# A change to a kernel

A Trainium2 kernel in Tile for eight cores. Each change is traced through the code before it is run; then its result is given, and at the end why.

## The inputs

From the reference program:

~~~python
kernel_name = 'mk_adj_preln_d2_adj_r2_8fb99b'
~~~

The reference program's inputs, by name, type and shape, before any split over the cores:

~~~text
x: bfloat16 [2048, 256]
adj: bfloat16 [2048, 2048]
L0_gnn_W_sa: bfloat16 [256, 256]
L0_gnn_a_sa: bfloat16 [1, 512]
L0_gnn_W_gcnb: bfloat16 [256, 256]
L0_gnn_b_gcnb: bfloat16 [256]
L0_gnn_Wa: bfloat16 [1, 512]
L0_gnn_ba: bfloat16 [1]
L0_gnn_Wb: bfloat16 [1, 512]
L0_gnn_bb: bfloat16 [1]
L1_gnn_weight: bfloat16 [256, 256]
L1_gnn_bias: bfloat16 [256]
L1_gnn_node_w: bfloat16 [256, 1]
L1_gnn_edge_w: bfloat16 [256, 256]
~~~

## The kernel

This version passes the check below.

~~~python
from concourse import mybir
from concourse.masks import make_identity
A = mybir.AluOpType
F = mybir.ActivationFunctionType
E = mybir.EngineType
f32 = mybir.dt.float32
bf = mybir.dt.bfloat16
X = mybir.AxisListType.X
NEG = -9000000000000000.0
def input_shard_spec():
    eight = ("core_a", "core_b", "hbm")
    return {"x": (eight, None), "adj": (eight, None)}
def kernel(tc, ins, outs):
    with tc.manual_schedule(engines={E.PE, E.DVE, E.Activation, E.Pool, E.SP}):
        emit(tc, ins, outs)
def emit(tc, ins, outs):
    nc = tc.nc
    out = outs[0]
    V, S, G, T = nc.vector, nc.scalar, nc.gpsimd, nc.tensor
    sp, ac = nc.sync, nc.scalar
    with tc.sbuf_pool(name="sb", bufs=1) as sb, tc.sbuf_pool(name="wk", bufs=2) as wk, tc.psum_pool(
        name="ps", bufs=1
    ) as ps:
        def bank(b, shape, dt, name):
            return ps.tile(list(shape), dt, name=name, offset=2048 * b)
        def late(dma, after):
            tc.add_manual_dep(
                dma.ins,
                after.ins.name,
                mybir.DependencyInfo(mybir.DependencyClass.Sync, mybir.DependencyReason.DATA),
                reason="keep the DMA engines free for the exchange",
            )
        sra = sb.tile([128, 8, 2], f32, name="sra")
        h0a = [sb.tile([128, 8, 256], bf, name=f"h0a{t}") for t in range(2)]
        hwa = sb.tile([128, 8, 516], bf, name="hwa")
        kTa = [sb.tile([128, 8, 256], bf, name=f"kTa{t}") for t in range(2)]
        supa = [sb.tile([128, 8, 129], f32, name=f"supa{t}") for t in range(2)]
        oa = [sb.tile([128, 8, 256], bf, name=f"oa{t}") for t in range(2)]
        xb = sb.tile([128, 2, 256], bf, name="xb")
        sp.dma_start(out=xb[:], in_=ins["x"][:, :].rearrange("(t p) d -> p t d", p=128))
        Wsa = sb.tile([128, 2, 256], bf, name="Wsa")
        sp.dma_start(out=Wsa[:], in_=ins["L0_gnn_W_sa"][:, :].rearrange("(k p) h -> p k h", p=128))
        rowA = sb.tile([4, 128], bf, name="rowA")
        sp.dma_start(out=rowA[:], in_=ins["L0_gnn_a_sa"][:, :].rearrange("o (r c) -> (o r) c", c=128))
        adj = sb.tile([128, 2, 2048], bf, name="adj")
        adjv = ins["adj"][:, :].rearrange("(t p) j -> p t j", p=128)
        for h in range(2):
            sp.dma_start(out=adj[:, :, h * 1024 : h * 1024 + 1024], in_=adjv[:, :, h * 1024 : h * 1024 + 1024])
        rowB = sb.tile([10, 128], bf, name="rowB")
        sp.dma_start(out=rowB[0:4, :], in_=ins["L0_gnn_Wa"][:, :].rearrange("o (r c) -> (o r) c", c=128))
        sp.dma_start(out=rowB[4:8, :], in_=ins["L0_gnn_Wb"][:, :].rearrange("o (r c) -> (o r) c", c=128))
        sp.dma_start(out=rowB[8:10, :], in_=ins["L1_gnn_node_w"][:, :].rearrange("(r c) o -> (r o) c", c=128))
        brow = sb.tile([128, 258], bf, name="brow")
        G.memset(brow[:], 0.0)
        row0 = sb.tile([128, 128], bf, name="row0")
        G.memset(row0[:], 0.0)
        G.memset(row0[0:1, :], 1.0)
        sp.dma_start(out=brow[0:1, 0:256], in_=ins["L0_gnn_b_gcnb"][:].unsqueeze(0))
        sp.dma_start(out=brow[0:1, 256:257], in_=ins["L0_gnn_ba"][:].unsqueeze(0))
        sp.dma_start(out=brow[0:1, 257:258], in_=ins["L0_gnn_bb"][:].unsqueeze(0))
        half = sb.tile([128, 2], f32, name="half")
        V.memset(half[:], -0.5)
        ones = sb.tile([128, 128], bf, name="ones")
        V.memset(ones[:], 1.0)
        onesf = sb.tile([128, 128], f32, name="onesf")
        V.memset(onesf[:], 1.0)
        tbl = sb.tile([128, 2], f32, name="tbl")
        S.activation(tbl[:], half[:], F.Exp)
        idn = sb.tile([128, 128], bf, name="idn")
        make_identity(nc, idn[:])
        cc_ctx = tc.collective(
            replica_groups=[list(range(8))],
            shared_outs=[t[:] for t in (sra, *h0a, hwa, *kTa, *supa, *oa)],
            sems=10,
        )
        with cc_ctx as cc:
            def bcast(i, dst, src):
                inc = cc.remote_dma_broadcast_einops(dst, src, remote_sem=cc.sems[i], repeat="R p f -> S p R f")
                cc.wait_inc(cc.sems[i], inc, acquire=[dst])
                return cc.last_trigger
            def spin(dst, n):
                for _ in range(n):
                    T.matmul(dst, lhsT=ones[:], rhs=ones[:, 0:1].to_broadcast([128, 512]), start=True, stop=True)
            warm = bank(0, [128, 512], f32, "warm")
            spin(warm[:], 5)
            st = sb.tile([128, 2, 6], f32, name="st")
            mv = sb.tile([128, 2, 2], f32, name="mv")
            ve = sb.tile([128, 2], f32, name="ve")
            r0 = sb.tile([128, 2], f32, name="r0")
            for t in range(2):
                V.bn_stats(st[:, t], xb[:, t])
            for t in range(2):
                V.bn_aggr(mv[:, t], st[:, t])
            V.tensor_scalar(ve[:], mv[:, :, 1], 1e-5, None, A.add)
            G.tensor_tensor(r0[:], ve[:], half[:], A.pow)
            hc = sb.tile([128, 2, 256], f32, name="hc")
            h0 = sb.tile([128, 2, 256], bf, name="h0")
            for t in range(2):
                V.tensor_scalar(hc[:, t], xb[:, t], mv[:, t, 0:1], 0.0, A.subtract, A.max)
            wtp = [bank(1 + 4 * hk, [128, 256], bf, f"wtp{hk}") for hk in range(2)]
            WsT = sb.tile([128, 2, 256], bf, name="WsT")
            for hk in range(2):
                for dk in range(2):
                    T.transpose(wtp[hk][:, dk * 128 : dk * 128 + 128], Wsa[:, dk, hk * 128 : hk * 128 + 128], idn[:])
                S.copy(WsT[:, hk], wtp[hk][:])
            ctp = bank(2, [128, 4], bf, "ctp")
            T.transpose(ctp[:], rowA[:], idn[0:4, 0:4])
            colA = sb.tile([128, 4], bf, name="colA")
            V.tensor_copy(colA[:], ctp[:])
            spin(warm[:], 1)
            wrp = bank(3, [128, 256], f32, "wrp")
            for hk in range(2):
                T.matmul(
                    wrp[:],
                    lhsT=colA[:, 2 + hk : 3 + hk].to_broadcast([128, 128]),
                    rhs=WsT[:, hk],
                    start=hk == 0,
                    stop=hk == 1,
                )
            wlp = bank(6, [128, 2], f32, "wlp")
            for dk in range(2):
                for hk in range(2):
                    T.matmul(
                        wlp[:, dk : dk + 1],
                        lhsT=WsT[:, hk, dk * 128 : dk * 128 + 128],
                        rhs=colA[:, hk : hk + 1],
                        start=hk == 0,
                        stop=hk == 1,
                    )
            adjT = sb.tile([128, 16, 256], bf, name="adjT")
            adp = []
            def adj_tr(q):
                adp.append(bank((4, 1, 6, 7)[q], [128, 4, 256], bf, f"adp{q}"))
                for jj in range(4):
                    J = 2 * (4 * (q // 2) + jj) + q % 2
                    for t in range(2):
                        T.transpose(adp[q][:, jj, t * 128 : t * 128 + 128], adj[:, t, J * 128 : J * 128 + 128], idn[:])
            S.activation(h0[:, 0], hc[:, 0], F.Copy, scale=r0[:, 0:1])
            V.tensor_scalar(h0[:, 1], hc[:, 1], r0[:, 1:2], None, A.mult)
            raw = sb.tile([128, 2], f32, name="raw")
            srm = sb.tile([128, 2], f32, name="srm")
            whi = sb.tile([128, 2], bf, name="whi")
            wlo = sb.tile([128, 2], bf, name="wlo")
            for t in range(2):
                junk = wk.tile([128, 256], f32, name="junk")
                V.tensor_tensor_reduce(junk[:], hc[:, t], wrp[:], 1.0, 0.0, A.mult, A.add, raw[:, t : t + 1])
                if t == 0:
                    V.tensor_copy(whi[:], wlp[:])
            V.tensor_tensor(wlo[:], wlp[:], whi[:], A.subtract)
            V.tensor_tensor(srm[:], raw[:], r0[:], A.mult)
            bcast(0, sra[:], srm[:])
            for t in range(2):
                bcast(1 + t, h0a[t][:], h0[:, t])
            htp = bank(2, [128, 2, 256], bf, "htp")
            for t in (1, 0):
                for k in range(2):
                    T.transpose(htp[:, k, t * 128 : t * 128 + 128], h0[:, t, k * 128 : k * 128 + 128], idn[:])
            hT = sb.tile([128, 2, 256], bf, name="hT")
            S.copy(hT[:], htp[:])
            adj_tr(0)
            slp = bank(5, [128, 256], f32, "slp")
            n = 0
            for k in range(2):
                for w in (whi, wlo):
                    T.matmul(slp[:], lhsT=w[:, k : k + 1].to_broadcast([128, 128]), rhs=hT[:, k], start=n == 0, stop=n == 3)
                    n += 1
            bjo = sb.tile([128, 2], f32, name="bjo")
            S.activation(bjo[:], srm[:], F.Exp, scale=-0.01)
            slb = sb.tile([128, 256], f32, name="slb")
            S.copy(slb[:], slp[:])
            V.tensor_copy(adjT[:, 0:4], adp[0][:])
            adj_tr(1)
            ctb = bank(0, [128, 10], bf, "ctb")
            colB = sb.tile([128, 10], bf, name="colB")
            T.transpose(ctb[:], rowB[:], idn[0:10, 0:10])
            hwp = bank(3, [128, 2, 256], f32, "hwp")
            for t in range(2):
                for k in range(2):
                    T.matmul(hwp[:, t], lhsT=hT[:, k, t * 128 : t * 128 + 128], rhs=Wsa[:, k], start=k == 0, stop=k == 1)
            slc = bank(4, [128, 2], f32, "slc")
            for t in range(2):
                n = 0
                for k in range(2):
                    for w in (whi, wlo):
                        T.matmul(
                            slc[:, t : t + 1],
                            lhsT=hT[:, k, t * 128 : t * 128 + 128],
                            rhs=w[:, k : k + 1],
                            start=n == 0,
                            stop=n == 3,
                        )
                        n += 1
            adj_tr(2)
            adj_tr(3)
            hw = sb.tile([128, 2, 258], bf, name="hw")
            for c in range(2):
                G.tensor_copy(hw[:, :, 256 + c], bjo[:])
            S.copy(adjT[:, 4:8], adp[1][:])
            S.copy(colB[:], ctb[:])
            for t in range(2):
                mark = S.activation(hw[:, t, 0:256], hwp[:, t], F.Copy, scale=bjo[:, t : t + 1])
            epb = sb.tile([128, 2], f32, name="epb")
            S.activation(epb[:], slc[:], F.Exp, scale=0.01)
            hwv = hwa[:].rearrange("p r (t f) -> p r t f", t=2)
            Wgx = sb.tile([128, 2, 258], bf, name="Wgx")
            late(sp.dma_start(out=Wgx[:, :, 0:256], in_=ins["L0_gnn_W_gcnb"][:, :].rearrange("(k p) h -> p k h", p=128)), mark)
            Ew = sb.tile([128, 2, 256], bf, name="Ew")
            sp.dma_start(out=Ew[:], in_=ins["L1_gnn_edge_w"][:, :].rearrange("(k p) h -> p k h", p=128))
            Wt = sb.tile([128, 2, 256], bf, name="Wt")
            sp.dma_start(out=Wt[:], in_=ins["L1_gnn_weight"][:, :].rearrange("(k p) h -> p k h", p=128))
            biasb = sb.tile([128, 256], bf, name="biasb")
            sp.dma_start(out=biasb[:], in_=ins["L1_gnn_bias"][:].partition_broadcast(128))
            ET = sb.tile([128, 16, 256], bf, name="ET")
            BIG = 1.0e9
            nms, zts = [], []
            def nm_g(g):
                nm = wk.tile([128, 4, 256], bf, name="nm")
                V.tensor_scalar(nm[:], adjT[:, g * 4 : g * 4 + 4], 0.0, BIG, A.is_equal, A.mult)
                nms.append(nm)
                zts.append(wk.tile([128, 4, 256], f32, name="zt", bufs=3))
            def sr_col(g, jj):
                return sra[:, 4 * (g // 2) + jj, g % 2 : g % 2 + 1]
            def z_g(g, lo, hi):
                for jj in range(lo, hi):
                    V.scalar_tensor_tensor(zts[g][:, jj], slb[:], sr_col(g, jj), nms[g][:, jj], A.add, A.max)
            zps = {}
            def z_pool_a(g, jj):
                zps[g] = wk.tile([128, 256], f32, name="zp")
                G.tensor_scalar(zps[g][:], slb[:], sr_col(g, jj), 0.0, A.add, A.max)
            def z_pool_b(g, jj):
                G.tensor_tensor(zts[g][:, jj], zps[g][:], nms[g][:, jj], A.add)
            def exp_g(g):
                S.activation(ET[:, g * 4 : g * 4 + 4], zts[g][:], F.Exp, scale=-0.99)
            agg = bank(0, [128, 512], f32, "agg")
            def t_mm(g):
                t = g % 2
                for rr in range(4):
                    r = 4 * (g // 2) + rr
                    for k in range(2):
                        T.matmul(
                            agg[:, k * 256 : k * 256 + 256],
                            lhsT=h0a[t][:, r, k * 128 : k * 128 + 128],
                            rhs=adjT[:, g * 4 + rr],
                            start=g == 0 and rr == 0 and k == 0,
                            stop=g == 3 and rr == 3 and k == 1,
                        )
            xbps = []
            def xb_bias(t):
                xbp = bank((2, 5)[t], [128, 258], f32, f"xbp{t}")
                xbps.append(xbp)
                T.matmul(xbp[:], lhsT=row0[:], rhs=brow[:], start=True, stop=False)
                for k in range(2):
                    T.matmul(
                        xbp[:, 256:258],
                        lhsT=hT[:, k, t * 128 : t * 128 + 128],
                        rhs=colB[:, 2 + k : 7 + k : 4],
                        start=False,
                        stop=False,
                    )
            nm_g(0)
            z_pool_a(1, 3)
            bcast(3, hwa[:], hw[:].rearrange("p t f -> p (t f)"))
            z_g(0, 0, 4)
            xb_bias(0)
            xb_bias(1)
            t_mm(0)
            nm_g(1)
            z_pool_b(1, 3)
            z_pool_a(2, 3)
            S.copy(adjT[:, 8:12], adp[2][:])
            exp_g(0)
            S.copy(adjT[:, 12:16], adp[3][:])
            z_g(1, 0, 3)
            t_mm(1)
            nm_g(2)
            z_pool_b(2, 3)
            z_pool_a(3, 3)
            exp_g(1)
            z_g(2, 0, 3)
            t_mm(2)
            nm_g(3)
            z_pool_b(3, 3)
            exp_g(2)
            z_g(3, 0, 3)
            t_mm(3)
            V.tensor_scalar(epb[:], epb[:], 1e-5, None, A.mult)
            TT = sb.tile([128, 2, 256], bf, name="TT")
            S.copy(TT[:], agg[:].rearrange("p (k i) -> p k i", k=2))
            exp_g(3)
            for k in range(2):
                V.tensor_copy(Wgx[:, k, 256:258], colB[:, k : 5 + k : 4])
            nmask = sb.tile([128, 2, 2048], bf, name="nmask")
            V.tensor_scalar(nmask[:, 0], adj[:, 0], 0.0, -NEG, A.is_le, A.mult)
            xh = sb.tile([128, 2, 256], f32, name="xh")
            V.tensor_scalar(xh[:], xb[:], 0.5, None, A.add)
            xa = [bank((1, 4)[t], [128, 257], f32, f"xa{t}") for t in range(2)]
            def u_mm(ti, lo, hi):
                for Q in range(lo, hi):
                    q = Q // 4
                    r, tj = 4 * (q // 2) + Q % 4, q % 2
                    T.matmul(
                        xa[ti][:],
                        lhsT=ET[:, Q, ti * 128 : ti * 128 + 128],
                        rhs=hwv[:, r, tj, 0:257],
                        start=Q == 0,
                        stop=Q == 15,
                    )
            atts, xbss, cas = [], [], []
            def xb_mm(t):
                for k in range(2):
                    T.matmul(xbps[t][:], lhsT=TT[:, k, t * 128 : t * 128 + 128], rhs=Wgx[:, k], start=False, stop=k == 1)
            u_mm(0, 0, 12)
            xb_mm(0)
            xb_mm(1)
            u_mm(0, 12, 16)
            for t in range(2):
                att = sb.tile([128, 2], f32, name=f"att{t}")
                S.activation(att[:], xbps[t][:, 256:258], F.Tanh, scale=0.5)
                atts.append(att)
            def xbs_t(t):
                att = atts[t]
                V.tensor_scalar(att[:], att[:], 0.5, 0.5, A.mult, A.add)
                xbs = sb.tile([128, 256], f32, name=f"xbs{t}")
                V.tensor_scalar(xbs[:], xbps[t][:, 0:256], att[:, 1:2], None, A.mult)
                xbss.append(xbs)
            u_mm(1, 0, 16)
            etp = bank(6, [128, 2, 256], bf, "etp")
            for hk in range(2):
                for dk in range(2):
                    T.transpose(etp[:, hk, dk * 128 : dk * 128 + 128], Ew[:, dk, hk * 128 : hk * 128 + 128], idn[:])
            EwT = sb.tile([128, 2, 256], bf, name="EwT")
            M = sb.tile([128, 2, 256], bf, name="M")
            mps = bank(7, [128, 512], f32, "mps")
            def m_mm():
                for dk in range(2):
                    for hk in range(2):
                        T.matmul(
                            mps[:, dk * 256 : dk * 256 + 256],
                            lhsT=EwT[:, hk, dk * 128 : dk * 128 + 128],
                            rhs=EwT[:, hk],
                            start=hk == 0,
                            stop=hk == 1,
                        )
            x1 = sb.tile([128, 2, 256], f32, name="x1")
            x1b = sb.tile([128, 2, 256], f32, name="x1b")
            h1 = sb.tile([128, 2, 256], bf, name="h1")
            h1T = sb.tile([128, 2, 2, 128], bf, name="h1T")
            gT = sb.tile([128, 2, 2, 128], bf, name="gT")
            sup = [sb.tile([128, 129], f32, name=f"sup{t}") for t in range(2)]
            y = sb.tile([128, 2, 256], f32, name="y")
            th = sb.tile([128, 2, 256], f32, name="th")
            st1 = sb.tile([128, 2, 6], f32, name="st1")
            mv1 = sb.tile([128, 2, 2], f32, name="mv1")
            ve1 = sb.tile([128, 2], f32, name="ve1")
            r1 = sb.tile([128, 2], f32, name="r1")
            c1 = sb.tile([128, 2, 256], f32, name="c1")
            ca = sb.tile([128, 2, 2], f32, name="ca")
            def tail_y(t):
                V.scalar_tensor_tensor(y[:, t], xa[t][:, 0:256], ca[:, t, 1:2], xbss[t][:], A.mult, A.add)
                S.activation(th[:, t], y[:, t], F.Tanh, scale=0.5)
            def tail_x(t):
                V.scalar_tensor_tensor(x1[:, t], th[:, t], 0.5, xh[:, t], A.mult, A.add)
            def tail_b(t):
                V.bn_stats(st1[:, t], x1[:, t])
            def tail_a(t):
                V.bn_aggr(mv1[:, t], st1[:, t])
            def tail_v(t):
                V.tensor_scalar(ve1[:, t : t + 1], mv1[:, t, 1:2], 1e-5, None, A.add)
                G.tensor_tensor(r1[:, t : t + 1], ve1[:, t : t + 1], half[:, 0:1], A.pow)
            def tail_m(t):
                V.tensor_scalar(c1[:, t], x1[:, t], mv1[:, t, 0:1], 0.0, A.subtract, A.max)
            def tail_h(t):
                V.tensor_scalar(h1[:, t], c1[:, t], r1[:, t : t + 1], None, A.mult)
                h1p = bank((0, 1)[t], [128, 2, 128], bf, f"h1p{t}")
                for k in range(2):
                    T.transpose(h1p[:, k], h1[:, t, k * 128 : k * 128 + 128], idn[:])
                return h1p
            def tail_t(t, h1p):
                V.tensor_copy(h1T[:, t], h1p[:])
                bcast(4 + t, kTa[t][:], h1T[:, t].rearrange("p k i -> p (k i)"))
            def tail_c(t, i):
                if i == 0:
                    V.tensor_tensor(ca[:, t, 0:1], xa[t][:, 256:257], epb[:, t : t + 1], A.add)
                elif i == 1:
                    V.reciprocal(ca[:, t, 0:1], ca[:, t, 0:1])
                else:
                    V.tensor_tensor(ca[:, t, 1:2], ca[:, t, 0:1], atts[t][:, 0:1], A.mult)
            def tail_g(t):
                gp = bank((3, 4)[t], [128, 2, 128], f32, f"gp{t}")
                for dk in range(2):
                    for k in range(2):
                        T.matmul(gp[:, dk], lhsT=M[:, k, dk * 128 : dk * 128 + 128], rhs=h1T[:, t, k], start=k == 0, stop=k == 1)
                S.activation(gT[:, t], gp[:], F.Copy, scale=-1.0)
            def tail_s(t):
                sup_p = bank(6 + t, [128, 257], f32, f"supp{t}")
                for k in range(2):
                    T.matmul(sup_p[:, 0:256], lhsT=h1T[:, t, k], rhs=Wt[:, k], start=k == 0, stop=k == 1)
                for k in range(2):
                    T.matmul(sup_p[:, 256:257], lhsT=h1T[:, t, k], rhs=colB[:, 8 + k : 9 + k], start=k == 0, stop=k == 1)
                S.copy(sup[t][:, 0:128].bitcast(bf), sup_p[:, 0:256])
                S.copy(sup[t][:, 128:129], sup_p[:, 256:257])
            xbs_t(0)
            for i in range(3):
                tail_c(0, i)
            tail_y(0)
            xbs_t(1)
            S.copy(EwT[:], etp[:])
            tail_x(0)
            idle = bank(2, [128, 512], f32, "idle")
            spin(idle[:], 3)
            m_mm()
            spin(idle[:], 1)
            tail_b(0)
            tail_c(1, 0)
            tail_a(0)
            tail_c(1, 1)
            tail_v(0)
            tail_c(1, 2)
            tail_m(0)
            tail_y(1)
            S.copy(M[:], mps[:].rearrange("p (k d) -> p k d", k=2))
            hp0 = tail_h(0)
            tail_x(1)
            tail_t(0, hp0)
            tail_b(1)
            tail_a(1)
            tail_v(1)
            tail_m(1)
            tail_g(0)
            tail_s(0)
            spin(idle[:], 2)
            V.tensor_scalar(nmask[:, 1], adj[:, 1], 0.0, -NEG, A.is_le, A.mult)
            mx = sb.tile([128, 2, 2], f32, name="mx")
            sm = sb.tile([128, 2, 3], f32, name="sm")
            na = sb.tile([128, 2], f32, name="na")
            eps, ems, Ps, pts, PTs = {}, {}, {}, {}, {}
            o_ps = {}
            def l1_e(t, c, part=range(4)):
                if part[0] == 0:
                    eps[t, c] = bank((4, 0)[t], [128, 2, 512], f32, f"ep{t}{c}")
                for i in part:
                    q, k = divmod(i, 2)
                    T.matmul(
                        eps[t, c][:, q],
                        lhsT=gT[:, t, k],
                        rhs=kTa[c][:, q * 4 : q * 4 + 4, k * 128 : k * 128 + 128],
                        start=k == 0,
                        stop=k == 1,
                    )
            def l1_max(t, c):
                em = wk.tile([128, 1024], f32, name="em")
                mk = nmask[:, t].rearrange("p (r u i) -> p r u i", u=2, i=128)[:, :, c]
                V.tensor_tensor_reduce(
                    em[:].rearrange("p (r i) -> p r i", i=128),
                    eps[t, c][:].rearrange("p q (r i) -> p (q r) i", i=128),
                    mk,
                    1.0,
                    3.0e38,
                    A.add,
                    A.min,
                    mx[:, t, c : c + 1],
                )
                ems[t, c] = em
            def l1_exp(t, c, i=0, pieces=1):
                if i == 0:
                    Ps[t, c] = wk.tile([128, 1024], bf, name="P")
                w = 1024 // pieces
                S.activation(
                    Ps[t, c][:, i * w : i * w + w],
                    ems[t, c][:, i * w : i * w + w],
                    F.Exp,
                    scale=-1.0,
                    bias=mx[:, t, c : c + 1],
                    accum_out=sm[:, t, c + i : c + i + 1],
                )
            def l1_tr(t, c, lo=0, hi=8):
                if lo == 0:
                    pts[t, c] = bank(2 + t, [128, 8, 128], bf, f"pt{t}{c}")
                for r in range(lo, hi):
                    T.transpose(pts[t, c][:, r], Ps[t, c][:, r * 128 : r * 128 + 128], idn[:])
            def l1_pt(t, c):
                PT = wk.tile([128, 8, 128], bf, name="PT")
                aT = adjT[:].rearrange("p (h u r) i -> p u h r i", h=2, u=2)[:, c, :, :, t * 128 : t * 128 + 128]
                V.tensor_tensor(
                    PT[:].rearrange("p (h r) i -> p h r i", h=2),
                    pts[t, c][:].rearrange("p (h r) i -> p h r i", h=2),
                    aT,
                    A.mult,
                )
                PTs[t, c] = [PT[:, r] for r in range(8)]
            def l1_last(t, c):
                PTs[t, c] = []
                for h in range(2):
                    pt = bank((3, 4)[h], [128, 4, 128], bf, f"ptl{h}")
                    for r in range(4):
                        T.transpose(pt[:, r], Ps[t, c][:, h * 512 + r * 128 : h * 512 + r * 128 + 128], idn[:])
                    PT = sb.tile([128, 4, 128], bf, name=f"PTl{h}")
                    V.tensor_tensor(PT[:], pt[:], adjT[:, h * 8 + c * 4 : h * 8 + c * 4 + 4, t * 128 : t * 128 + 128], A.mult)
                    PTs[t, c] += [PT[:, r] for r in range(4)]
            def l1_av(t, c):
                o_ps[t, c] = bank({(0, 0): 6, (1, 0): 7, (0, 1): 5, (1, 1): 1}[t, c], [128, 256], f32, f"ops{t}{c}")
                sv = supa[c][:, :, 0:128].bitcast(bf)
                for r in range(8):
                    T.matmul(o_ps[t, c][:], lhsT=PTs[t, c][r], rhs=sv[:, r], start=r == 0, stop=r == 7)
            lg = sb.tile([128, 2, 8], f32, name="lg")
            lm = sb.tile([128, 1], f32, name="lm")
            gm = sb.tile([1, 1], f32, name="gm")
            ngm = sb.tile([128, 1], f32, name="ngm")
            le = sb.tile([128, 16], f32, name="le")
            ls = sb.tile([128, 1], f32, name="ls")
            oe = sb.tile([128, 2], f32, name="oe")
            lr = sb.tile([128, 1], f32, name="lr")
            idf = sb.tile([128, 128], f32, name="idf")
            G.tensor_copy(idf[:], idn[:])
            wsm = sb.tile([128, 2, 6], f32, name="wsm")
            def wsl(t):
                return (wsm[:, t, a:b] for a, b in ((0, 1), (1, 3), (3, 5), (5, 6)))
            def l1_w0(t):
                m, w, ws, den = wsl(t)
                V.tensor_tensor(m, mx[:, t, 0:1], mx[:, t, 1:2], A.min)
                S.activation(w, mx[:, t], F.Exp, scale=-1.0, bias=m)
            def l1_w1(t):
                m, w, ws, den = wsl(t)
                if t == 1:
                    V.tensor_tensor(sm[:, t, 1:2], sm[:, t, 1:2], sm[:, t, 2:3], A.add)
                V.tensor_tensor(ws, w, sm[:, t, 0:2], A.mult)
            def l1_w2(t):
                m, w, ws, den = wsl(t)
                V.tensor_tensor(den, ws[:, 0:1], ws[:, 1:2], A.add)
            def l1_w3(t):
                m, w, ws, den = wsl(t)
                V.reciprocal(den, den)
            def l1_n(t):
                m, w, ws, den = wsl(t)
                V.tensor_scalar(w, w, den, na[:, t : t + 1], A.mult, A.mult)
            accs = {}
            def l1_acc(t):
                w = wsm[:, t, 1:3]
                accs[t] = wk.tile([128, 256], f32, name="acc")
                V.scalar_tensor_tensor(accs[t][:], o_ps[t, 0][:], w[:, 0:1], x1b[:, t], A.mult, A.add)
            def l1_out(t):
                w = wsm[:, t, 1:3]
                ob = wk.tile([128, 256], bf, name="ob")
                V.scalar_tensor_tensor(ob[:], o_ps[t, 1][:], w[:, 1:2], accs[t][:], A.mult, A.add)
                ov = out[:, :].rearrange("(r u p) d -> p r u d", r=8, u=2)
                bcast(8 + t, oa[t][:], ob[:])
                sp.dma_start(out=ov[:, :, t], in_=oa[t][:])
            hp1 = tail_h(1)
            tail_t(1, hp1)
            spin(idle[:], 1)
            tail_g(1)
            tail_s(1)
            spin(idle[:], 1)
            l1_e(0, 0)
            bcast(6, supa[0][:], sup[0][:])
            bcast(7, supa[1][:], sup[1][:])
            for t in range(2):
                G.tensor_tensor(x1b[:, t], x1[:, t], biasb[:], A.add)
            l1_max(0, 0)
            l1_exp(0, 0)
            l1_e(1, 0)
            l1_max(1, 0)
            l1_exp(1, 0)
            l1_e(0, 1)
            l1_max(0, 1)
            l1_exp(0, 1)
            l1_tr(0, 0)
            l1_pt(0, 0)
            l1_e(1, 1)
            l1_tr(1, 0)
            for t in range(2):
                V.tensor_copy(lg[:, t], supa[t][:, :, 128])
            V.reduce_max(lm[:], lg[:].rearrange("p t r -> p (t r)"), X)
            l1_max(1, 1)
            l1_exp(1, 1, 0, 2)
            lmp = bank(4, [1, 128], f32, "lmp")
            l1_tr(0, 1)
            T.transpose(lmp[:], lm[:], idf[:])
            l1_av(0, 0)
            l1_pt(0, 1)
            V.tensor_reduce(gm[:], lmp[:], X, A.max, negate=True)
            gmp = bank(0, [128, 1], f32, "gmp")
            l1_pt(1, 0)
            T.matmul(gmp[:], lhsT=onesf[0:1, :], rhs=gm[:], start=True, stop=True)
            l1_av(0, 1)
            l1_w0(0)
            V.tensor_copy(ngm[:], gmp[:])
            S.activation(le[:], lg[:].rearrange("p t r -> p (t r)"), F.Exp, bias=ngm[:], accum_out=ls[:])
            l1_w0(1)
            for t in range(2):
                S.activation(oe[:, t : t + 1], sup[t][:, 128:129], F.Exp, bias=ngm[:])
            l1_exp(1, 1, 1, 2)
            lsp = bank(0, [128, 1], f32, "lsp")
            T.matmul(lsp[:], lhsT=onesf[:], rhs=ls[:], start=True, stop=True)
            l1_w1(0)
            V.reciprocal(lr[:], lsp[:])
            l1_w2(0)
            V.tensor_scalar(na[:], oe[:], lr[:], None, A.mult)
            l1_w3(0)
            l1_last(1, 1)
            l1_n(0)
            l1_av(1, 0)
            l1_av(1, 1)
            l1_acc(0)
            l1_w1(1)
            l1_out(0)
            l1_w2(1)
            l1_w3(1)
            l1_n(1)
            l1_acc(1)
            l1_out(1)
~~~

## The check

Each version is built for the chip and then run in the instruction-level simulator with its race detector on. The run must end, and the outputs must be finite and agree with the reference within bounds. A version can fail by a data race, a semaphore race, a deadlock, NaN or inf, wrong values, a read of memory that it has not written, or a refusal by the build. The simulator fills memory that was never written with NaN and refuses most reads of bytes that still belong to an earlier tile. Tile gives a tile its slot at its first write; tiles of one tag take their slots in the order in which the code first writes them, while other ready work may be reordered; a deadlock over slots is found when the kernel is built.

## Change 1, to the kernel above

~~~diff
--- before.py
+++ after.py
@@ -32,7 +32,7 @@
             )
         sra = sb.tile([128, 8, 2], f32, name="sra")
         h0a = [sb.tile([128, 8, 256], bf, name=f"h0a{t}") for t in range(2)]
-        hwa = sb.tile([128, 8, 516], bf, name="hwa")
+        hwa = [sb.tile([128, 8, 258], bf, name=f"hwa{t}") for t in range(2)]
         kTa = [sb.tile([128, 8, 256], bf, name=f"kTa{t}") for t in range(2)]
         supa = [sb.tile([128, 8, 129], f32, name=f"supa{t}") for t in range(2)]
         oa = [sb.tile([128, 8, 256], bf, name=f"oa{t}") for t in range(2)]
@@ -70,8 +70,8 @@
         make_identity(nc, idn[:])
         cc_ctx = tc.collective(
             replica_groups=[list(range(8))],
-            shared_outs=[t[:] for t in (sra, *h0a, hwa, *kTa, *supa, *oa)],
-            sems=10,
+            shared_outs=[t[:] for t in (sra, *h0a, *hwa, *kTa, *supa, *oa)],
+            sems=11,
         )
         with cc_ctx as cc:
             def bcast(i, dst, src):
@@ -132,7 +132,7 @@
             def adj_tr(q):
                 adp.append(bank((4, 1, 6, 7)[q], [128, 4, 256], bf, f"adp{q}"))
                 for jj in range(4):
-                    J = 2 * (4 * (q // 2) + jj) + q % 2
+                    J = 2 * (4 * (q % 2) + jj) + q // 2
                     for t in range(2):
                         T.transpose(adp[q][:, jj, t * 128 : t * 128 + 128], adj[:, t, J * 128 : J * 128 + 128], idn[:])
             S.activation(h0[:, 0], hc[:, 0], F.Copy, scale=r0[:, 0:1])
@@ -169,14 +169,14 @@
             slb = sb.tile([128, 256], f32, name="slb")
             S.copy(slb[:], slp[:])
             V.tensor_copy(adjT[:, 0:4], adp[0][:])
+            hwp = bank(3, [128, 2, 256], f32, "hwp")
+            for t in range(2):
+                for k in range(2):
+                    T.matmul(hwp[:, t], lhsT=hT[:, k, t * 128 : t * 128 + 128], rhs=Wsa[:, k], start=k == 0, stop=k == 1)
             adj_tr(1)
             ctb = bank(0, [128, 10], bf, "ctb")
             colB = sb.tile([128, 10], bf, name="colB")
             T.transpose(ctb[:], rowB[:], idn[0:10, 0:10])
-            hwp = bank(3, [128, 2, 256], f32, "hwp")
-            for t in range(2):
-                for k in range(2):
-                    T.matmul(hwp[:, t], lhsT=hT[:, k, t * 128 : t * 128 + 128], rhs=Wsa[:, k], start=k == 0, stop=k == 1)
             slc = bank(4, [128, 2], f32, "slc")
             for t in range(2):
                 n = 0
@@ -195,13 +195,12 @@
             hw = sb.tile([128, 2, 258], bf, name="hw")
             for c in range(2):
                 G.tensor_copy(hw[:, :, 256 + c], bjo[:])
+            for t in range(2):
+                mark = S.activation(hw[:, t, 0:256], hwp[:, t], F.Copy, scale=bjo[:, t : t + 1])
+            S.copy(colB[:], ctb[:])
             S.copy(adjT[:, 4:8], adp[1][:])
-            S.copy(colB[:], ctb[:])
-            for t in range(2):
-                mark = S.activation(hw[:, t, 0:256], hwp[:, t], F.Copy, scale=bjo[:, t : t + 1])
             epb = sb.tile([128, 2], f32, name="epb")
             S.activation(epb[:], slc[:], F.Exp, scale=0.01)
-            hwv = hwa[:].rearrange("p r (t f) -> p r t f", t=2)
             Wgx = sb.tile([128, 2, 258], bf, name="Wgx")
             late(sp.dma_start(out=Wgx[:, :, 0:256], in_=ins["L0_gnn_W_gcnb"][:, :].rearrange("(k p) h -> p k h", p=128)), mark)
             Ew = sb.tile([128, 2, 256], bf, name="Ew")
@@ -219,7 +218,7 @@
                 nms.append(nm)
                 zts.append(wk.tile([128, 4, 256], f32, name="zt", bufs=3))
             def sr_col(g, jj):
-                return sra[:, 4 * (g // 2) + jj, g % 2 : g % 2 + 1]
+                return sra[:, 4 * (g % 2) + jj, g // 2 : g // 2 + 1]
             def z_g(g, lo, hi):
                 for jj in range(lo, hi):
                     V.scalar_tensor_tensor(zts[g][:, jj], slb[:], sr_col(g, jj), nms[g][:, jj], A.add, A.max)
@@ -229,21 +228,25 @@
                 G.tensor_scalar(zps[g][:], slb[:], sr_col(g, jj), 0.0, A.add, A.max)
             def z_pool_b(g, jj):
                 G.tensor_tensor(zts[g][:, jj], zps[g][:], nms[g][:, jj], A.add)
-            def exp_g(g):
-                S.activation(ET[:, g * 4 : g * 4 + 4], zts[g][:], F.Exp, scale=-0.99)
-            agg = bank(0, [128, 512], f32, "agg")
-            def t_mm(g):
-                t = g % 2
+            def exp_g(g, lo=0, hi=4):
+                S.activation(ET[:, g * 4 + lo : g * 4 + hi], zts[g][:, lo:hi], F.Exp, scale=-0.99)
+            agg = [None, None]
+            TT = sb.tile([128, 2, 256], bf, name="TT")
+            def t_mm(ti, g):
+                t = g // 2
+                if g == 0:
+                    agg[ti] = bank((0, 3)[ti], [128, 2, 128], f32, f"agg{ti}")
                 for rr in range(4):
-                    r = 4 * (g // 2) + rr
                     for k in range(2):
                         T.matmul(
-                            agg[:, k * 256 : k * 256 + 256],
-                            lhsT=h0a[t][:, r, k * 128 : k * 128 + 128],
-                            rhs=adjT[:, g * 4 + rr],
+                            agg[ti][:, k],
+                            lhsT=h0a[t][:, 4 * (g % 2) + rr, k * 128 : k * 128 + 128],
+                            rhs=adjT[:, g * 4 + rr, ti * 128 : ti * 128 + 128],
                             start=g == 0 and rr == 0 and k == 0,
                             stop=g == 3 and rr == 3 and k == 1,
                         )
+            def t_ev(ti):
+                S.copy(TT[:, :, ti * 128 : ti * 128 + 128], agg[ti][:])
             xbps = []
             def xb_bias(t):
                 xbp = bank((2, 5)[t], [128, 258], f32, f"xbp{t}")
@@ -257,73 +260,86 @@
                         start=False,
                         stop=False,
                     )
+            xa = [None, None]
+            def u_mm(ti, g):
+                if g == 0:
+                    xa[ti] = bank((1, 4)[ti], [128, 257], f32, f"xa{ti}")
+                for rr in range(4):
+                    T.matmul(
+                        xa[ti][:],
+                        lhsT=ET[:, g * 4 + rr, ti * 128 : ti * 128 + 128],
+                        rhs=hwa[g // 2][:, 4 * (g % 2) + rr, 0:257],
+                        start=g == 0 and rr == 0,
+                        stop=g == 3 and rr == 3,
+                    )
+            def xb_mm(t):
+                for k in range(2):
+                    T.matmul(xbps[t][:], lhsT=TT[:, k, t * 128 : t * 128 + 128], rhs=Wgx[:, k], start=False, stop=k == 1)
+            atts, xbss = [], []
+            def att_t(t):
+                att = sb.tile([128, 2], f32, name=f"att{t}")
+                S.activation(att[:], xbps[t][:, 256:258], F.Tanh, scale=0.5)
+                atts.append(att)
             nm_g(0)
             z_pool_a(1, 3)
-            bcast(3, hwa[:], hw[:].rearrange("p t f -> p (t f)"))
-            z_g(0, 0, 4)
+            for t in range(2):
+                bcast(3 + 7 * t, hwa[t][:], hw[:, t])
+            z_g(0, 0, 3)
+            nm_g(1)
+            z_g(0, 3, 4)
             xb_bias(0)
             xb_bias(1)
-            t_mm(0)
-            nm_g(1)
+            t_mm(0, 0)
+            t_mm(0, 1)
             z_pool_b(1, 3)
             z_pool_a(2, 3)
             S.copy(adjT[:, 8:12], adp[2][:])
             exp_g(0)
             S.copy(adjT[:, 12:16], adp[3][:])
-            z_g(1, 0, 3)
-            t_mm(1)
+            z_g(1, 0, 2)
             nm_g(2)
+            z_g(1, 2, 3)
+            t_mm(1, 0)
+            t_mm(1, 1)
             z_pool_b(2, 3)
             z_pool_a(3, 3)
             exp_g(1)
-            z_g(2, 0, 3)
-            t_mm(2)
+            z_g(2, 0, 2)
             nm_g(3)
+            z_g(2, 2, 3)
+            t_mm(0, 2)
+            t_mm(0, 3)
             z_pool_b(3, 3)
             exp_g(2)
             z_g(3, 0, 3)
-            t_mm(3)
+            t_ev(0)
+            u_mm(0, 0)
+            u_mm(0, 1)
+            exp_g(3, 0, 2)
+            exp_g(3, 2, 4)
             V.tensor_scalar(epb[:], epb[:], 1e-5, None, A.mult)
-            TT = sb.tile([128, 2, 256], bf, name="TT")
-            S.copy(TT[:], agg[:].rearrange("p (k i) -> p k i", k=2))
-            exp_g(3)
             for k in range(2):
                 V.tensor_copy(Wgx[:, k, 256:258], colB[:, k : 5 + k : 4])
             nmask = sb.tile([128, 2, 2048], bf, name="nmask")
             V.tensor_scalar(nmask[:, 0], adj[:, 0], 0.0, -NEG, A.is_le, A.mult)
             xh = sb.tile([128, 2, 256], f32, name="xh")
             V.tensor_scalar(xh[:], xb[:], 0.5, None, A.add)
-            xa = [bank((1, 4)[t], [128, 257], f32, f"xa{t}") for t in range(2)]
-            def u_mm(ti, lo, hi):
-                for Q in range(lo, hi):
-                    q = Q // 4
-                    r, tj = 4 * (q // 2) + Q % 4, q % 2
-                    T.matmul(
-                        xa[ti][:],
-                        lhsT=ET[:, Q, ti * 128 : ti * 128 + 128],
-                        rhs=hwv[:, r, tj, 0:257],
-                        start=Q == 0,
-                        stop=Q == 15,
-                    )
-            atts, xbss, cas = [], [], []
-            def xb_mm(t):
-                for k in range(2):
-                    T.matmul(xbps[t][:], lhsT=TT[:, k, t * 128 : t * 128 + 128], rhs=Wgx[:, k], start=False, stop=k == 1)
-            u_mm(0, 0, 12)
+            t_mm(1, 2)
+            u_mm(0, 2)
             xb_mm(0)
+            t_mm(1, 3)
+            u_mm(0, 3)
+            att_t(0)
+            t_ev(1)
+            for g in range(4):
+                u_mm(1, g)
             xb_mm(1)
-            u_mm(0, 12, 16)
-            for t in range(2):
-                att = sb.tile([128, 2], f32, name=f"att{t}")
-                S.activation(att[:], xbps[t][:, 256:258], F.Tanh, scale=0.5)
-                atts.append(att)
             def xbs_t(t):
                 att = atts[t]
                 V.tensor_scalar(att[:], att[:], 0.5, 0.5, A.mult, A.add)
                 xbs = sb.tile([128, 256], f32, name=f"xbs{t}")
                 V.tensor_scalar(xbs[:], xbps[t][:, 0:256], att[:, 1:2], None, A.mult)
                 xbss.append(xbs)
-            u_mm(1, 0, 16)
             etp = bank(6, [128, 2, 256], bf, "etp")
             for hk in range(2):
                 for dk in range(2):
@@ -399,11 +415,12 @@
                     T.matmul(sup_p[:, 256:257], lhsT=h1T[:, t, k], rhs=colB[:, 8 + k : 9 + k], start=k == 0, stop=k == 1)
                 S.copy(sup[t][:, 0:128].bitcast(bf), sup_p[:, 0:256])
                 S.copy(sup[t][:, 128:129], sup_p[:, 256:257])
+                S.copy(lgo[:, t : t + 1], sup_p[:, 256:257])
+            lgo = sb.tile([128, 2], f32, name="lgo")
             xbs_t(0)
             for i in range(3):
                 tail_c(0, i)
             tail_y(0)
-            xbs_t(1)
             S.copy(EwT[:], etp[:])
             tail_x(0)
             idle = bank(2, [128, 512], f32, "idle")
@@ -411,17 +428,18 @@
             m_mm()
             spin(idle[:], 1)
             tail_b(0)
-            tail_c(1, 0)
             tail_a(0)
-            tail_c(1, 1)
             tail_v(0)
-            tail_c(1, 2)
             tail_m(0)
+            att_t(1)
+            xbs_t(1)
+            hp0 = tail_h(0)
+            for i in range(3):
+                tail_c(1, i)
+            tail_t(0, hp0)
             tail_y(1)
             S.copy(M[:], mps[:].rearrange("p (k d) -> p k d", k=2))
-            hp0 = tail_h(0)
             tail_x(1)
-            tail_t(0, hp0)
             tail_b(1)
             tail_a(1)
             tail_v(1)
@@ -431,7 +449,8 @@
             spin(idle[:], 2)
             V.tensor_scalar(nmask[:, 1], adj[:, 1], 0.0, -NEG, A.is_le, A.mult)
             mx = sb.tile([128, 2, 2], f32, name="mx")
-            sm = sb.tile([128, 2, 3], f32, name="sm")
+            sm = sb.tile([128, 2, 2], f32, name="sm")
+            sm2 = sb.tile([128, 1], f32, name="sm2")
             na = sb.tile([128, 2], f32, name="na")
             eps, ems, Ps, pts, PTs = {}, {}, {}, {}, {}
             o_ps = {}
@@ -448,7 +467,7 @@
                         stop=k == 1,
                     )
             def l1_max(t, c):
-                em = wk.tile([128, 1024], f32, name="em")
+                em = wk.tile([128, 1024], f32, name="em", bufs=4)
                 mk = nmask[:, t].rearrange("p (r u i) -> p r u i", u=2, i=128)[:, :, c]
                 V.tensor_tensor_reduce(
                     em[:].rearrange("p (r i) -> p r i", i=128),
@@ -463,7 +482,7 @@
                 ems[t, c] = em
             def l1_exp(t, c, i=0, pieces=1):
                 if i == 0:
-                    Ps[t, c] = wk.tile([128, 1024], bf, name="P")
+                    Ps[t, c] = wk.tile([128, 1024], bf, name="P", bufs=4)
                 w = 1024 // pieces
                 S.activation(
                     Ps[t, c][:, i * w : i * w + w],
@@ -471,7 +490,7 @@
                     F.Exp,
                     scale=-1.0,
                     bias=mx[:, t, c : c + 1],
-                    accum_out=sm[:, t, c + i : c + i + 1],
+                    accum_out=sm2[:] if i else sm[:, t, c : c + 1],
                 )
             def l1_tr(t, c, lo=0, hi=8):
                 if lo == 0:
@@ -479,14 +498,8 @@
                 for r in range(lo, hi):
                     T.transpose(pts[t, c][:, r], Ps[t, c][:, r * 128 : r * 128 + 128], idn[:])
             def l1_pt(t, c):
-                PT = wk.tile([128, 8, 128], bf, name="PT")
-                aT = adjT[:].rearrange("p (h u r) i -> p u h r i", h=2, u=2)[:, c, :, :, t * 128 : t * 128 + 128]
-                V.tensor_tensor(
-                    PT[:].rearrange("p (h r) i -> p h r i", h=2),
-                    pts[t, c][:].rearrange("p (h r) i -> p h r i", h=2),
-                    aT,
-                    A.mult,
-                )
+                PT = wk.tile([128, 8, 128], bf, name="PT", bufs=4)
+                V.tensor_tensor(PT[:], pts[t, c][:], adjT[:, c * 8 : c * 8 + 8, t * 128 : t * 128 + 128], A.mult)
                 PTs[t, c] = [PT[:, r] for r in range(8)]
             def l1_last(t, c):
                 PTs[t, c] = []
@@ -495,12 +508,14 @@
                     for r in range(4):
                         T.transpose(pt[:, r], Ps[t, c][:, h * 512 + r * 128 : h * 512 + r * 128 + 128], idn[:])
                     PT = sb.tile([128, 4, 128], bf, name=f"PTl{h}")
-                    V.tensor_tensor(PT[:], pt[:], adjT[:, h * 8 + c * 4 : h * 8 + c * 4 + 4, t * 128 : t * 128 + 128], A.mult)
+                    V.tensor_tensor(PT[:], pt[:], adjT[:, c * 8 + h * 4 : c * 8 + h * 4 + 4, t * 128 : t * 128 + 128], A.mult)
                     PTs[t, c] += [PT[:, r] for r in range(4)]
-            def l1_av(t, c):
-                o_ps[t, c] = bank({(0, 0): 6, (1, 0): 7, (0, 1): 5, (1, 1): 1}[t, c], [128, 256], f32, f"ops{t}{c}")
+                    yield
+            def l1_av(t, c, lo=0, hi=8):
+                if lo == 0:
+                    o_ps[t, c] = bank({(0, 0): 6, (1, 0): 7, (0, 1): 5, (1, 1): 1}[t, c], [128, 256], f32, f"ops{t}{c}")
                 sv = supa[c][:, :, 0:128].bitcast(bf)
-                for r in range(8):
+                for r in range(lo, hi):
                     T.matmul(o_ps[t, c][:], lhsT=PTs[t, c][r], rhs=sv[:, r], start=r == 0, stop=r == 7)
             lg = sb.tile([128, 2, 8], f32, name="lg")
             lm = sb.tile([128, 1], f32, name="lm")
@@ -512,34 +527,20 @@
             lr = sb.tile([128, 1], f32, name="lr")
             idf = sb.tile([128, 128], f32, name="idf")
             G.tensor_copy(idf[:], idn[:])
-            wsm = sb.tile([128, 2, 6], f32, name="wsm")
-            def wsl(t):
-                return (wsm[:, t, a:b] for a, b in ((0, 1), (1, 3), (3, 5), (5, 6)))
-            def l1_w0(t):
-                m, w, ws, den = wsl(t)
-                V.tensor_tensor(m, mx[:, t, 0:1], mx[:, t, 1:2], A.min)
-                S.activation(w, mx[:, t], F.Exp, scale=-1.0, bias=m)
-            def l1_w1(t):
-                m, w, ws, den = wsl(t)
-                if t == 1:
-                    V.tensor_tensor(sm[:, t, 1:2], sm[:, t, 1:2], sm[:, t, 2:3], A.add)
-                V.tensor_tensor(ws, w, sm[:, t, 0:2], A.mult)
-            def l1_w2(t):
-                m, w, ws, den = wsl(t)
-                V.tensor_tensor(den, ws[:, 0:1], ws[:, 1:2], A.add)
-            def l1_w3(t):
-                m, w, ws, den = wsl(t)
-                V.reciprocal(den, den)
-            def l1_n(t):
-                m, w, ws, den = wsl(t)
-                V.tensor_scalar(w, w, den, na[:, t : t + 1], A.mult, A.mult)
+            mm = sb.tile([128, 2], f32, name="mm")
+            dm = sb.tile([128, 2, 2], f32, name="dm")
+            wm = sb.tile([128, 2, 2], f32, name="wm")
+            wsu = sb.tile([128, 2, 2], f32, name="wsu")
+            den = sb.tile([128, 2], f32, name="den")
+            rdn = sb.tile([128, 2], f32, name="rdn")
+            wf = sb.tile([128, 2, 2], f32, name="wf")
             accs = {}
             def l1_acc(t):
-                w = wsm[:, t, 1:3]
+                w = wf[:, t]
                 accs[t] = wk.tile([128, 256], f32, name="acc")
                 V.scalar_tensor_tensor(accs[t][:], o_ps[t, 0][:], w[:, 0:1], x1b[:, t], A.mult, A.add)
             def l1_out(t):
-                w = wsm[:, t, 1:3]
+                w = wf[:, t]
                 ob = wk.tile([128, 256], bf, name="ob")
                 V.scalar_tensor_tensor(ob[:], o_ps[t, 1][:], w[:, 1:2], accs[t][:], A.mult, A.add)
                 ov = out[:, :].rearrange("(r u p) d -> p r u d", r=8, u=2)
@@ -573,39 +574,40 @@
             V.reduce_max(lm[:], lg[:].rearrange("p t r -> p (t r)"), X)
             l1_max(1, 1)
             l1_exp(1, 1, 0, 2)
+            l1_exp(1, 1, 1, 2)
             lmp = bank(4, [1, 128], f32, "lmp")
-            l1_tr(0, 1)
             T.transpose(lmp[:], lm[:], idf[:])
             l1_av(0, 0)
+            V.tensor_reduce(gm[:], lmp[:], X, A.max, negate=True)
+            l1_tr(0, 1)
+            l1_pt(1, 0)
+            gmp = bank(0, [128, 1], f32, "gmp")
+            T.matmul(gmp[:], lhsT=onesf[0:1, :], rhs=gm[:], start=True, stop=True)
+            V.tensor_tensor(mm[:], mx[:, :, 0], mx[:, :, 1], A.min)
             l1_pt(0, 1)
-            V.tensor_reduce(gm[:], lmp[:], X, A.max, negate=True)
-            gmp = bank(0, [128, 1], f32, "gmp")
-            l1_pt(1, 0)
-            T.matmul(gmp[:], lhsT=onesf[0:1, :], rhs=gm[:], start=True, stop=True)
-            l1_av(0, 1)
-            l1_w0(0)
+            V.tensor_tensor(dm[:], mx[:], mm[:].unsqueeze(2).to_broadcast([128, 2, 2]), A.subtract)
+            S.activation(wm[:], dm[:], F.Exp, scale=-1.0)
             V.tensor_copy(ngm[:], gmp[:])
             S.activation(le[:], lg[:].rearrange("p t r -> p (t r)"), F.Exp, bias=ngm[:], accum_out=ls[:])
-            l1_w0(1)
-            for t in range(2):
-                S.activation(oe[:, t : t + 1], sup[t][:, 128:129], F.Exp, bias=ngm[:])
-            l1_exp(1, 1, 1, 2)
+            S.activation(oe[:], lgo[:], F.Exp, bias=ngm[:])
+            last = l1_last(1, 1)
+            next(last)
+            l1_av(1, 0)
+            next(last)
             lsp = bank(0, [128, 1], f32, "lsp")
             T.matmul(lsp[:], lhsT=onesf[:], rhs=ls[:], start=True, stop=True)
-            l1_w1(0)
+            l1_av(0, 1)
+            l1_av(1, 1)
+            V.tensor_tensor(sm[:, 1, 1:2], sm[:, 1, 1:2], sm2[:], A.add)
             V.reciprocal(lr[:], lsp[:])
-            l1_w2(0)
-            V.tensor_scalar(na[:], oe[:], lr[:], None, A.mult)
-            l1_w3(0)
-            l1_last(1, 1)
-            l1_n(0)
-            l1_av(1, 0)
-            l1_av(1, 1)
+            V.tensor_tensor(wsu[:], wm[:], sm[:], A.mult)
+            V.tensor_tensor(den[:], wsu[:, :, 0], wsu[:, :, 1], A.add)
+            V.reciprocal(den[:], den[:])
+            V.tensor_tensor(rdn[:], den[:], oe[:], A.mult)
+            V.scalar_tensor_tensor(
+                wf[:], wm[:], lr[:], rdn[:].unsqueeze(2).to_broadcast([128, 2, 2]), A.mult, A.mult
+            )
             l1_acc(0)
-            l1_w1(1)
+            l1_acc(1)
             l1_out(0)
-            l1_w2(1)
-            l1_w3(1)
-            l1_n(1)
-            l1_acc(1)
             l1_out(1)
~~~

### Trace

1. Hunks in order.
 - `hwa` becomes two [128, 8, 258] tiles; `shared_outs` lists both and `sems` goes from 10 to 11.
 - `adj_tr` and `sr_col` swap `q % 2` with `q // 2`.
 - `hwp` (bank 3) moves ahead of `adj_tr(1)`; the ACT copies are reordered.
 - `exp_g` takes a range; `agg` splits into banks 0 and 3; `t_mm`, `t_ev`, `u_mm`, `xb_mm` and `att_t` are interleaved.
 - The `nm_g` and `z_g` calls interleave (tags `nm`, `zt`, `zp`).
 - `lgo` is added, and row tile 1's attention moves later.
 - `sm` shrinks and `sm2` appears; `em`, `P` and `PT` get `bufs=4`.
 - `l1_pt` and `l1_last` re-index `adjT`; `l1_last` becomes a generator, and `l1_av` takes a range.
 - The softmax combine is rewritten with `mm, dm, wm, wsu, den, rdn, wf`.

2. Do all users agree on the new `adjT` order? For q=0, `J = 2 * (4 * (q % 2) + jj) + q // 2` gives 0,2,4,6; q=1 gives 8,10,12,14; q=2 gives 1,3,5,7; q=3 gives 9 to 15 odd. With J = 2r+t, slot 4q+jj equals 8t+r. `sr_col(2, 3)` reads `sra[:, 3, 1:2]`, and slot 11 is t=1, r=3. `t_mm` uses `h0a[g // 2][:, 4*(g%2)+rr]`, and `u_mm` uses `hwa[g // 2]` with the same row. `l1_pt` reads `adjT[:, c * 8 : c * 8 + 8]`, r=0..7 for t=c; `l1_last` reads `c * 8 + h * 4`. All agree, and no use of the old order is left.

3. Does the split exchange collide on a semaphore? `bcast(3 + 7 * t, hwa[t][:], hw[:, t])` uses 3 and 10. Others use 0, 1, 2, 4, 5, 6, 7, 8 and 9, so eleven indices are each used once. Source and destination have the form of `bcast(1 + t, h0a[t][:], h0[:, t])`. The source columns 0:256 come from ACT and 256:258 from Pool, both earlier in the code, and `hw` is never rewritten. Each destination is its own tile, read first in `u_mm`, after the acquire.

4. Is `hwp` legal in bank 3 earlier? Its predecessor `wrp` is last read by `tensor_tensor_reduce`, above. ACT then runs the `hw` activations, the `colB` copy and the `adjT[:, 4:8]` copy; their producers on PE precede and need none of those results. `mark` is still set before `late`.

5. Slots of `nm` (2). DVE order: nm0, z0(0..2), nm1, z0(3), z1(0,1), nm2, z1(2), z2(0,1), nm3, z2(2), z3. nm2 takes nm0's slot, whose last reader z0(3) is ahead. nm3 takes nm1's: readers z1(2), ahead on DVE, and `z_pool_b(1, 3)` on Pool, which needs only nm1 and `zps[1]`. No cycle.
 `zt` (3): zts[3] is first written by `z_pool_b(3, 3)` and takes zts[0]'s slot after `exp_g(0)`, which needs only z_g(0). `zps[3]` needs zps[1], consumed by `z_pool_b(1, 3)` earlier on Pool.

6. Are masks read before the transposed data exist? nm_g(1) follows `S.copy(adjT[:, 4:8]...)`. nm_g(2) and nm_g(3) follow the copies of 8:12 and 12:16. ACT runs 8:12, exp_g(0), 12:16; exp_g(0) waits on DVE's z0(3), which sits ahead of nm_g(2). This closes without a loop.

7. PSUM accumulation in `agg`. Bank 0 held `ctb`, read by the colB copy; bank 3 held `hwp`, read by the `hw` activations; both reads precede. The Trainium skill says a start clears the whole bank's written bits per quadrant, and a later non-start matmul overwrites where they are clear. In `agg[ti]` only g=0, rr=0, k=0 starts. Its column block k=1 first meets clear bits, overwrites, then adds. Groups 0 and 1 sit in different banks, so interleaving cannot clear one with the other. `xa` starts once per tile in bank 1 (after adp1) and bank 4 (after slc, read by `epb`).

8. `xb_mm(0)` needs `TT[:, k, 0:128]` from `t_ev(0)`, and `Wgx` columns 256:258 from `V.tensor_copy`, both earlier. `xb_mm(1)` follows `t_ev(1)`, which follows `t_mm(1, 3)`. ACT order exp2, t_ev(0), exp3a, exp3b, att0, t_ev(1) waits only for PE work that precedes each. PE's `u_mm(0, 3)` waits for exp3b, queued before att0.

9. Is `atts[1]` used too early? `att_t(1)` and `xbs_t(1)` run before `tail_c(1, i)` and `tail_y(1)`, so the in-place rescale precedes `atts[t][:, 0:1]`. `idle` (bank 2) follows xbp0's readers `att_t(0)` and `xbs_t(0)`. Bank 5 holds xbp1 until `l1_e(0, 0)`, well after `xbs_t(1)`. `h1p0` in bank 0 follows `t_ev(0)`; `gp0` in bank 3 follows `t_ev(1)`. M is copied before `tail_g(0)`.

10. `lgo` is bound after `tail_s` is defined, but before its first call; `tail_s(0)` and `tail_s(1)` fill both columns before `S.activation(oe[:], lgo[:], ...)`.

11. The end's banks. `lmp` (4) follows `l1_max(0, 1)`. `pt01` (2) follows `l1_pt(0, 0)`. `gmp` (0) follows `l1_max(1, 1)`. First `next(last)`: ptl0 in bank 3 follows `l1_pt(1, 0)`, moved ahead. Second: ptl1 in bank 4 follows the `gm` reduction of lmp. `lsp` (0) follows the `ngm` copy. ops01 (5) and ops11 (1) follow the last maxima. Two `next` calls fill `PTs[1, 1]` with eight entries, since each `+=` is ahead of its `yield`; `l1_av(1, 1)` comes after both.

12. In-order cycle at the end? PE: lmp, av00, tr01, gmp, ptl0, av10, ptl1, lsp. DVE: gm, pt10, mm, pt01, dm, ngm, PTl0, PTl1. PE's gmp needs gm; DVE's pt01 needs tr01, before gmp; ngm needs gmp. ACT has both halves of exp(1,1) ahead of wm and le. lsp needs `ls`, from le, which needs ngm. Every edge points forward.

13. Values. `dm = mx - mm`, `wm = exp(-dm)` equals the old exp(m - mx). `sm2` takes the second half and is added into `sm[:, 1, 1:2]` before `wsu`; `sm`'s four entries each have a writer. `wf = wm * lr * (oe / den)` equals the old product. `wf` is written before `l1_acc`. Broadcast inputs are zero-step SBUF reads, and the per-partition scalar `lr` is [128, 1] f32. `na` is left with no access at all, so no unwritten read comes of it.

14. Space: growth is 8 KiB for `em`, 4 for `P` and 4 for `PT`. Shown tiles come to about 112 KiB in `sb` and 55 KiB in `wk`, far below about 208 KiB. Four slots for four tiles also remove those reuse waits.

15. Weighing: no fault found. The riskiest new access is the split `agg` with a single start for two column blocks; `start=g == 0 and rr == 0 and k == 0`, in a bank of its own, closes it. The second risk, slot reuse of `nm`, is closed by `z_g(0, 3, 4)` standing before `nm_g(2)`. The forecast is a pass.

Verdict before the run: it passes the check (chance of passing: 88 in 100).

### Result

The version passed the check.

## Why change 1 passed

A near version read memory that it had not written, or went out of bounds:

~~~text
concourse.bass_interp.WorkerFailure: Worker process crashed during simulation: 1 (exit code 1), 2 (exit code 1), 3 (exit code 1), 4 (exit code 1), 5 (exit code 1), 6 (exit code 1), 7 (exit code 1), 8 (exit code 1)
Worker 1 raised RuntimeError: Attempt to read data for sbuf tensor TT_303 (id: 55) accessed memory that's uninitialized
(The other workers' errors are in this exception's `raised`, and on stderr.)
~~~

From that version to this one:

~~~diff
--- before.py
+++ after.py
@@ -276,4 +276,9 @@
                 for k in range(2):
                     T.matmul(xbps[t][:], lhsT=TT[:, k, t * 128 : t * 128 + 128], rhs=Wgx[:, k], start=False, stop=k == 1)
+            atts, xbss = [], []
+            def att_t(t):
+                att = sb.tile([128, 2], f32, name=f"att{t}")
+                S.activation(att[:], xbps[t][:, 256:258], F.Tanh, scale=0.5)
+                atts.append(att)
             nm_g(0)
             z_pool_a(1, 3)
@@ -325,12 +330,9 @@
             t_mm(1, 3)
             u_mm(0, 3)
+            att_t(0)
+            t_ev(1)
             for g in range(4):
                 u_mm(1, g)
             xb_mm(1)
-            atts, xbss = [], []
-            def att_t(t):
-                att = sb.tile([128, 2], f32, name=f"att{t}")
-                S.activation(att[:], xbps[t][:, 256:258], F.Tanh, scale=0.5)
-                atts.append(att)
             def xbs_t(t):
                 att = atts[t]
@@ -416,6 +418,4 @@
                 S.copy(lgo[:, t : t + 1], sup_p[:, 256:257])
             lgo = sb.tile([128, 2], f32, name="lgo")
-            att_t(0)
-            t_ev(1)
             xbs_t(0)
             for i in range(3):
~~~

The place that breaks in the near version is the second half of `TT`. The kernel before change 1 filled all of `TT` with one `S.copy(TT[:], agg[:]...)`, traced before either `xb_mm`. Change 1 splits that copy: `t_ev(0)` writes columns 0:128 and `t_ev(1)` writes 128:256, and `xb_mm(1)` reads `TT[:, k, 128:256]`. Dependencies come from the access history in traced order, so only a write traced earlier can make the matmul wait.

Here `t_ev(1)` stands after `t_mm(1, 3)`, which completes `agg[1]`, and before the `u_mm(1, g)` loop and `xb_mm(1)`. The copy therefore waits for the sums, and the matmul waits for the copy.

In the near version `t_ev(1)` stood just before `xbs_t(0)`, after `xb_mm(1)`. The matmul then had no earlier writer of those columns, and the later copy could only be ordered after the read. The run stopped on `sbuf tensor TT_303` as "uninitialized". The message names no instruction, but only `xb_mm` reads `TT`, and the columns of `xb_mm(0)` are written earlier by `t_ev(0)`; the reader is therefore `xb_mm(1)`. The other moved lines, the definition of `att_t` and the call `att_t(0)`, do not touch `TT`.

The deciding rule, that a read-after-write dependency needs an earlier traced write, follows from the code's order and fits the message. No chip run of either version is shown.

The trace in hindsight. Step 8 decided it: `xb_mm(1)` "follows `t_ev(1)`, which follows `t_mm(1, 3)`", the exact order the near version lacked. Step 15 nevertheless ranked the `agg` start flag as the riskiest access.

Two statements are false. Step 8 says the ACT sequence "waits only for PE work that precedes each"; `exp_g(2)` and both `exp_g(3)` pieces wait for `zts`, written by DVE and, for jj=3, by Pool. Step 14 says "Four slots for four tiles"; `PT` has three tiles, from `l1_pt` of (0,0), (1,0) and (0,1), because `l1_last` uses `PTl0` and `PTl1`.

The pass settles, for the simulator, the `nm` slot order and the PSUM bank reuse. No step rested on left-out lines.

To carry over. When one copy that fills a tile is split into parts, check for each part that its write is traced before the first read of exactly those columns, and after the last accumulation it copies.
